# A change to a kernel

A Trainium2 kernel in raw Bass. Each change is traced through the code before it is run; then its result is given, and at the end why.

## The inputs

The reference program's inputs, by name, type and shape:

~~~text
L0_attn_x: float32 [1, 2048, 128]
L0_attn_Wq: float32 [128, 128]
L0_attn_Wk: float32 [128, 128]
L0_attn_Wv: float32 [128, 128]
L0_attn_Wqkv: float32 [384, 128]
L0_attn_bqkv: float32 [384]
L0_attn_Wop: float32 [32, 128]
L0_attn_W2: float32 [1, 32]
L0_attn_b2: float32 [1]
L0_ffn_Wqkv: float32 [6, 128, 3072]
L0_ffn_q_scale: float32 [6, 64]
L0_ffn_k_scale: float32 [6, 64]
L0_ffn_Wo: float32 [6, 1024, 128]
L0_ffn_ln_g: float32 [6, 128]
L0_ffn_ln_b: float32 [6, 128]
L0_ffn_W1: float32 [6, 128, 682]
L0_ffn_b1: float32 [6, 682]
L0_ffn_W2: float32 [6, 341, 128]
L0_ffn_b2: float32 [6, 128]
~~~

## The kernel

This version passes the check below. Parts that the changes do not touch are left out, as marked.

~~~python
from contextlib import ExitStack
import concourse.bass as bass
from concourse import mybir
F32 = mybir.dt.float32
I32 = mybir.dt.int32
BF16 = mybir.dt.bfloat16
ALU = mybir.AluOpType
ACT = mybir.ActivationFunctionType
AX = mybir.AxisListType.X
P = 128
L = 2048
D = 128
HALF = D // 2
TILES = L // P
DEPTH = 6
HEADS = 16
DH = 64
PAIRS = HEADS // 2
INNER = HEADS * DH
WIN = 32
WINS = P // WIN
SLOTS = 2 * WIN
HID = int(D * 4 * 2 / 3)
HCH = (HID + P - 1) // P
CHUNK = [min(P, HID - c * P) for c in range(HCH)]
UNITS = DEPTH * TILES
DUOS = UNITS // 2
W2T = 2 * P
PAD = WIN
# ... lines 30 to 36 stand in the diff
GH = 4
GD = D // GH
LEARNED = 32
WINDOWS = (32.0, 64.0, 128.0, 256.0)
BIG = 1e18
class Step:
    def __init__(self, s, block):
        self.s, self.block = s, block
    def on(self, lag):
        return 0 <= self.s - lag < UNITS
    def unit(self, lag):
        return self.s - lag
    def tiles(self, u):
        return self.block * UNITS + min(max(u + 1, 0), UNITS)
    def duo_on(self, lag):
        return (self.s - lag) % 2 == 0 and 0 <= (self.s - lag) // 2 < DUOS
    def duo(self, lag):
        return (self.s - lag) // 2
    def duos(self, d):
        return self.block * DUOS + min(max(d + 1, 0), DUOS)
# ... lines 57 to 67 left out
def shifts(block, u):
    return block * (UNITS // 3) + u // 3 + 1 if u >= 0 else 0
def duo_col(d):
    return PAD + d % (TILES // 2) * W2T
def duo_layer(d):
    return d // (TILES // 2)
def wait(eng, sem, value):
    if value > 0:
        eng.wait_ge(sem, value)
# ... lines 77 to 79 left out
def build(nc, x, fWqkv, fqs, fks, fWo, fg, fb, fW1, fb1, fW2, fb2,
          aWqT, aWqkvT, abqkT, abv, aWopT, aW2T, ab2,
          c_rope, c_decay, c_mask, c_ident, c_dist, out):
    vo_scr = nc.dram_tensor("vo_scr", (DEPTH, P, HEADS * D), F32, kind="Internal").ap()
    w1_scr = nc.dram_tensor("w1_scr", (DEPTH, P, 2 * HID), F32, kind="Internal").ap()
    ctx = ExitStack()
    with ctx:
        def sb(name, shape, dt=F32):
            return ctx.enter_context(nc.sbuf_tensor(name, shape, dt))
        def sem(name):
            return ctx.enter_context(nc.semaphore(name))
        x_res = sb("x_res", [P, TILES, D])
        stream = sb("stream", [P, PAD + L + 2])
# ... lines 93 to 101 stand in the diff
        ln_g = sb("ln_g", [P, DEPTH])
        ln_b = sb("ln_b", [P, DEPTH])
        b1_in = sb("b1_in", [P, DEPTH, HCH, 2])
        b1 = sb("b1", [P, DEPTH, HCH, 2])
        b2_col = sb("b2_col", [P, DEPTH])
        w_qk = sb("w_qk", [P, 2, 2 * INNER])
        w_vo = sb("w_vo", [P, 2, HEADS, D])
        w_1 = sb("w_1", [P, 2, 2 * HID])
        w_2 = sb("w_2", [P, 2, HCH * D])
# ... lines 111 to 116 left out
        def carve(n):
            a = arena[:, used[0]:used[0] + n]
            used[0] += n
            assert used[0] <= ARENA, used[0]
            return a
        k_t = [carve(PAIRS * (WIN + P)).rearrange("p (c t) -> p c t", c=PAIRS) for _ in range(2)]
        x_win = [carve(2 * D).rearrange("p (k d) -> p k d", k=2) for _ in range(3)]
# ... lines 124 to 130 left out
        prob = carve(HEADS * SLOTS)
        prob_t = carve(INNER)
        g_t = [carve(HEADS * W2T).rearrange("p (h j t) -> p h j t", h=HEADS, j=2) for _ in range(2)]
        xn = carve(W2T)
        xn_t = carve(W2T)
        gelu = carve(HCH * W2T).rearrange("p (c t) -> p c t", c=HCH)
        hid = carve(HCH * W2T).rearrange("p (c t) -> p c t", c=HCH)
        small0 = used[0]
        junk = carve(2 * P)
        ss = carve(2 * HEADS + 2)
        ny = carve(2 * HEADS + 2)
        nu = carve(2 * HEADS + 2)
        rn = [carve(2 * HEADS + 2) for _ in range(2)]
        smax = carve(HEADS)
        ssum = carve(HEADS)
        rsum = carve(HEADS)
        small1 = used[0]
        table = [carve(4 * DH) for _ in range(3)]
# ... lines 149 to 155 stand in the diff
        g_v = carve(L).rearrange("p (t d) -> p t d", d=D)
        g_dist = carve(L)
        g_s = [[carve(L) for _ in range(2)] for _ in range(2)]
        g_pt = [carve(L) for _ in range(GH)]
# ... lines 160 to 175 left out
        G_UNITS = TILES * GH // 2
# ... lines 177 to 185 left out
        def ln_tile(n, t):
            if n == 2:
                c0 = (3 - t // 4) * 512 + t % 4 * D
                return g_dist[:, c0:c0 + D]
            return (ln_scratch, ln_between)[n][:, t * D:(t + 1) * D]
        A = ctx.enter_context(nc.psum_tensor("ps_a", [P, 1024], F32))
        TT = ctx.enter_context(nc.psum_tensor("ps_t", [P, 1024], F32))
        T = [TT[:, n * 512:(n + 1) * 512] for n in range(2)]
        S = ctx.enter_context(nc.psum_tensor("ps_s", [P, 1024], F32))
        H = [ctx.enter_context(nc.psum_tensor(f"ps_h{n}", [P, 512], F32)) for n in range(2)]
        def s_bank(k, e):
            return (A, S)[k % 2][:, e * 512:e * 512 + 512]
        def t_bank(gidx):
            return (T[0], T[1], H[1][:])[gidx % 3]
        def start_bank(g):
            return (T[0], T[1], S[:, 0:512], S[:, 512:1024])[g]
        def post_banks(g):
# ... lines 203 to 210 stand in the diff
        (ln_stats, ln_mv, ln_rstd, ln_norm, ln_ps, ln_lo) = map(
            sem, "ln_stats ln_mv ln_rstd ln_norm ln_ps ln_lo".split())
        post_ps, post_add, stream_in = map(sem, "post_ps post_add stream_in".split())
        fold_in, wvt_ps, wvt_sb, vo_ps, vo_sb, bias_ps, bias_sb, w1g_done, fold_out0, fold_out1 = map(
            sem, "fold_in wvt_ps wvt_sb vo_ps vo_sb bias_ps bias_sb w1g_done fold_out0 fold_out1".split())
        fold_out = (fold_out0, fold_out1)
        (table_ready, proj_q, proj_k, raw_q, raw_k, sq_q, sq_k, t1_q, t1_k, red_q, red_k, sw_q, sw_k, add_q, add_k,
         root_step, root_done, rot_q, rot_k) = map(
            sem, ("table_ready proj_q proj_k raw_q raw_k sq_q sq_k t1_q t1_k red_q red_k sw_q sw_k add_q add_k "
                  "root_step root_done rot_q rot_k").split())
# ... lines 221 to 226 stand in the diff
            sem, "mix_ps y1_ps res1 cen_ps var_done xn_done xnt_ps xnt_sb h_ps gelu_done hid_done y2_ps res2".split())
        (g_qin, g_qin_sb, g_relu_sb, g_q_ps, g_k_ps, g_q_sb, g_k_sb, g_v_ps, g_v_sb) = map(
            sem, "g_qin g_qin_sb g_relu_sb g_q_ps g_k_ps g_q_sb g_k_sb g_v_ps g_v_sb".split())
        g_w2_done, g_hps, g_hsb, g_zps, g_zc, g_thr_done = map(
            sem, "g_w2_done g_hps g_hsb g_zps g_zc g_thr_done".split())
# ... lines 232 to 238 stand in the diff
        block = ctx.enter_context(nc.Block())
        @block.sync
        def _(sp):
            for t0 in range(0, TILES, 4):
                sp.dma_start(x_res[:, t0:t0 + 4, :],
                             x[0].rearrange("(t p) d -> p t d", p=P)[:, t0:t0 + 4, :]).then_inc(x_in, 16)
# ... lines 245 to 248 left out
            def load_w1(layer):
                sp.dma_start(w_1[:, layer % 2, :], fW1[layer]).then_inc(w1_in, 16)
            def load_w2(layer, landed):
                sp.dma_start(w_2[:, layer % 2, :].rearrange("p (c n) -> p c n", c=HCH), fW2[layer]).then_inc(landed, 16)
            def load_qk(layer):
                sp.dma_start(w_qk[:, layer % 2, :], fWqkv[layer][:, 0:2 * INNER]).then_inc(w_in, 16)
                load_w2(layer, w_in)
            def load_folded(layer):
                sp.dma_start(w_vo[:, layer % 2].rearrange("p h n -> p (h n)"), vo_scr[layer]).then_inc(w_in, 16)
                sp.dma_start(w_1[:, layer % 2, :], w1_scr[layer]).then_inc(w_in, 16)
            def load_gain(l0, l1, landed):
                gain = qk_gain[:].rearrange("p l (a h d) -> p l a h d", a=4, h=2)
                for a, src in ((0, fqs), (2, fks)):
                    row = src.rearrange("l (h d) -> l h d", h=2)
                    sp.dma_start(qk_gain[:, l0:l1, a * DH:(a + 1) * DH], src[l0:l1].partition_broadcast(P))\
                      .then_inc(landed, 16)
                    for h in range(2):
                        sp.dma_start(gain[:, l0:l1, a + 1, h, :], row[l0:l1, 1 - h, :].partition_broadcast(P))\
                          .then_inc(landed, 16)
            sp.dma_start(ident[:], c_ident).then_inc(id_in, 16)
# ... lines 269 to 277 stand in the diff
            sp.dma_start(rope[:, 4:TILES, :], c_rope[:, 4:TILES, :]).then_inc(late_in, 16)
            load_gain(1, DEPTH, late_in)
            sp.dma_start(b2_col[:], fb2).then_inc(late_in, 16)
            for c in range(HCH):
                for e in range(2):
                    sp.dma_start(b1_in[0:CHUNK[c], :, c, e],
                                 fb1[:, e * HID + c * P:e * HID + c * P + CHUNK[c]].rearrange("l k -> k l"),
                                 allow_slow_non_contiguous=True)\
                      .then_inc(late_in, 16)
            load_w2(0, late_in)
            def shift_rows(st):
                u = st.unit(0)
                here, above = x_win[u % 3], x_win[(u - 1) % 3]
                sp.wait_ge(xw_sb, st.tiles(u))
                wait(sp, mean_ps, st.tiles(u - 3))
                sp.dma_start(here[WIN:P, 0, :], here[0:P - WIN, 1, :]).then_inc(shifted[u % 3], 16)
                sp.dma_start(here[0:WIN, 0, :], above[P - WIN:P, 1, :]).then_inc(shifted[u % 3], 16)
# ... lines 295 to 300 left out
            def first_stack(st):
# ... lines 302 to 312 left out
                if layer < DEPTH and layer >= 2 and t == 8:
                    sp.wait_ge(y2_ps, (layer - 1) * TILES // 2)
# ... lines 315 to 322 left out
            def second_stack(st):
# ... lines 324 to 328 left out
                if 2 <= layer < DEPTH and t == 8:
                    sp.wait_ge(y2_ps, DUOS + (layer - 1) * TILES // 2)
# ... lines 331 to 337 left out
            for dst, src in ((g_dist, c_dist), (g_w[:, 0:D], aWqT), (g_w[:, D:4 * D], aWqkvT),
# ... lines 339 to 342 left out
                sp.dma_start(dst, src).then_inc(g_win, 16)
# ... lines 344 to 349 left out
            for g in range(4):
                sp.wait_ge(post_add, 4 + g + 1)
                sp.dma_start(out[0].rearrange("(t p) d -> p t d", p=P)[:, 4 * g:4 * g + 4, :],
                             x_res[:, 4 * g:4 * g + 4, :]).then_inc(out_done, 16)
            sp.wait_ge(out_done, 4 * 16)
        @block.gpsimd
        def _(pool):
# ... lines 357 to 370 left out
            def body(st):
                def swap_halves(u, n, raw_s, sw_s):
# ... lines 373 to 375 left out
                    pool.tensor_tensor(swapped.rearrange("p (c d) -> p c d", d=DH),
                                       raw[n].rearrange("p (c d) -> p c d", d=DH),
                                       tab.unsqueeze(1).to_broadcast([P, HEADS, DH]), ALU.mult).then_inc(sw_s, 1)
                def add_swapped(u, n, sw_s, t1_s, add_s):
# ... lines 380 to 382 left out
                    pool.tensor_tensor(r, r, swapped, ALU.add).then_inc(add_s, 1)
                def normalise(u, n, add_s, rot_s):
                    r = rot[n][u % 2].rearrange("p (h d) -> p h d", d=DH)
                    pool.wait_ge(add_s, st.tiles(u))
                    pool.wait_ge(root_done, st.roots(u))
                    pool.tensor_tensor(r, r, rn[u % 2][:, n * HEADS:(n + 1) * HEADS].unsqueeze(2)
                                       .to_broadcast([P, HEADS, DH]), ALU.mult).then_inc(rot_s, 1)
# ... lines 390 to 401 left out
            def zero_blocks():
                pool.memset(arena[:, 0:zeroed], 0.0).then_inc(zero_done, 1)
            zero_blocks()
            pool.wait_ge(misc_done, 1)
            layer_norm_rstd(0)
            pool.wait_ge(gain_in, 16 * GAIN_DMAS)
# ... lines 408 to 410 left out
            pool.wait_ge(halo, UNITS)
            for part in range(1, 7):
                layer_norm_rstd(part)
            pool.wait_ge(g_upd, TILES)
# ... lines 415 to 419 left out
        def _(dve):
# ... lines 421 to 438 left out
            def post(n, g):
                dve.wait_ge(post_ps, 4 * n + g + 1)
                for h, bank in enumerate(post_banks(g)):
                    dst = x_res[:, 4 * g:4 * g + 4, h * HALF:(h + 1) * HALF]
                    last = dve.scalar_tensor_tensor(dst, bank[:, 0:4 * HALF].rearrange("p (t d) -> p t d", t=4),
                                                    0.5, dst, ALU.mult, ALU.add)
                last.then_inc(post_add, 1)
            root_steps = [0]
# ... lines 447 to 481 stand in the diff
                    tab = table[u % 3][:, 2 * n * DH:(2 * n + 1) * DH]
                    dve.wait_ge(raw_s, st.tiles(u))
                    dve.wait_ge(table_ready, st.tiles(u))
                    wait(dve, turned, 2 * st.tiles(u - 2))
                    dve.tensor_tensor(rot[n][u % 2].rearrange("p (h d) -> p h d", d=DH),
                                      A[:].rearrange("p (h d) -> p h d", d=DH),
                                      tab.unsqueeze(1).to_broadcast([P, HEADS, DH]), ALU.mult).then_inc(t1_s, 1)
                def sums(u, n, sq_s, red_s):
                    dve.wait_ge(sq_s, st.tiles(u))
                    dve.tensor_reduce(ss[:, n * HEADS:(n + 1) * HEADS], square[n].rearrange("p (h d) -> p h d", d=DH),
                                      AX, ALU.add).then_inc(red_s, 1)
                def hidden(d, c):
                    k = CHUNK[c]
                    dve.wait_ge(gelu_done, HCH * st.duos(d - 1) + c + 1)
                    wait(dve, y2_ps, st.duos(d - 1))
                    dve.scalar_tensor_tensor(hid[0:k, c, :], H[0][0:k, 0:W2T], b1[0:k, duo_layer(d), c, 0:1],
                                             gelu[0:k, c, :], ALU.add, ALU.mult).then_inc(hid_done, 1)
                u, even = st.unit(0), st.s % 2 == 0
                if even and st.duo_on(8):
                    hidden(st.duo(8), 1)
                if st.on(1) or st.duo_on(7):
                    roots(st)
                if st.s == UNITS + 5:
                    post(st.block, 0)
                    post(st.block, 1)
                if st.on(2):
# ... lines 508 to 520 stand in the diff
                       .then_inc(sub_done, 1)
                if even and st.duo_on(8):
                    hidden(st.duo(8), 2)
                if folded_at(st) and folded_at(st)[1] == 3:
                    fold_bias(folded_at(st)[0])
                if st.on(0):
                    first_part(u, 0, raw_q, qt_ps, t1_q)
                    sums(u, 0, sq_q, red_q)
                if st.on(2):
                    dve.wait_ge(exp_done, st.tiles(v))
                    dve.tensor_reduce(ssum, s3, AX, ALU.add).then_inc(sum_done, 1)
# ... lines 532 to 534 left out
                    dve.tensor_tensor(prob.rearrange("p (h k) -> p h k", k=SLOTS), s3,
                                      rsum.unsqueeze(2).to_broadcast([P, HEADS, SLOTS]), ALU.mult)\
                       .then_inc(prob_done, 1)
                if st.on(0):
                    first_part(u, 1, raw_k, kt_ps, t1_k)
                if not even and st.duo_on(7):
                    hidden(st.duo(7), 0)
                if st.on(2):
# ... lines 543 to 548 stand in the diff
                    post(st.block, 2)
                    if st.block == 0:
                        dve.wait_ge(post_add, 3)
                        layer_norm_stats(1)
                if folded_at(st) and folded_at(st)[1] == 3:
                    fold_gain(folded_at(st)[0])
                if even and st.duo_on(8):
                    d = st.duo(8)
                    c0, b = duo_col(d), duo_layer(d)
                    dve.wait_ge(y2_ps, st.duos(d))
                    lo, hi = stream[0:HALF, c0:c0 + W2T], stream[HALF:P, c0 + 1:c0 + 1 + W2T]
                    dve.scalar_tensor_tensor(lo, H[0][0:HALF, W2T:2 * W2T], b2_col[0:HALF, b:b + 1], lo,
                                             ALU.add, ALU.add)
                    dve.scalar_tensor_tensor(hi, H[0][HALF:P, W2T:2 * W2T], b2_col[HALF:P, b:b + 1], hi,
                                             ALU.add, ALU.add).then_inc(res2, 1)
            def start(n, blk):
                for g in range(4):
                    c0 = PAD + g * 512
                    dve.wait_ge(ln_ps, 4 * n + g + 1)
                    dve.tensor_copy(stream[HALF:P, c0 + 1:c0 + 513], start_bank(g)[HALF:P, :]).then_inc(start_hi, 1)
            def fold_bias(layer):
                if layer == 0:
                    dve.wait_ge(late_in, 16 * LATE_DMAS)
# ... lines 572 to 574 left out
                dve.tensor_tensor(b1[0:CHUNK[2], layer, 2, :], hb[0:CHUNK[2], 2, :], b1_in[0:CHUNK[2], layer, 2, :],
                                  ALU.add).then_inc(bias_sb, 1)
            def fold_gain(layer):
                dve.wait_ge(bias_ps, layer + 1)
                dve.tensor_scalar(w_1[:, layer % 2, :], w_1[:, layer % 2, :], ln_g[:, layer:layer + 1], None,
                                  ALU.mult).then_inc(w1g_done, 1)
            dve.memset(spare[:], 0.0).then_inc(spare_done, 1)
            dve.memset(stream[:, 0:PAD], 0.0)
            dve.memset(stream[HALF:P, PAD:PAD + 1], 0.0).then_inc(stream_in, 1)
            dve.wait_ge(x_in, 64)
            layer_norm_stats(0)
# ... lines 586 to 595 stand in the diff
            layer_norm_stats(2)
            dve.wait_ge(sw_k, UNITS)
            dve.wait_ge(sq_k, UNITS)
            layer_norm(1)
            layer_norm(2)
            dve.wait_ge(g_win, 16 * G_DMAS)
            dve.tensor_reduce(g_w2, ident[:].rearrange("p (g k) -> p g k", g=GH), AX, ALU.add).then_inc(g_w2_done, 1)
            dve.wait_ge(g_w2_done, 1)
            dve.tensor_scalar(g_w2, g_w2, g_w[:, 4 * D + LEARNED:4 * D + LEARNED + 1], None, ALU.mult)\
# ... lines 605 to 610 left out
            def values(g):
                dve.wait_ge(g_v_ps, g + 1)
                dve.tensor_tensor(g_v[:, 4 * g:4 * g + 4, :],
                                  A[:, g % 2 * 512:g % 2 * 512 + 512].rearrange("p (t d) -> p t d", d=D),
                                  g_bv.unsqueeze(1).to_broadcast([P, 4, D]), ALU.add).then_inc(g_v_sb, 1)
# ... lines 616 to 627 left out
            dve.tensor_scalar(g_dx, g_dx, 1.0, None, ALU.add).then_inc(g_zc, 1)
# ... lines 629 to 652 left out
            def mask_rows(n, e):
                t, keys = n // 2, L - n // 2 * P
                h = n % 2 * 2 + e
                dve.tensor_scalar(g_mask[n % 2][e][:, 0:keys], g_dist[:, 0:keys], g_thr[:, t, h:h + 1], -BIG,
                                  ALU.is_gt, ALU.mult).then_inc(g_msk, 1)
# ... lines 658 to 698 left out
        def _(act):
            def body(st):
                def hidden(d, c):
                    k = CHUNK[c]
                    act.wait_ge(h_ps, HCH * st.duos(d - 1) + c + 1)
                    wait(act, hid_done, HCH * st.duos(d - 1))
                    act.activation(gelu[0:k, c, :], H[0][0:k, W2T:2 * W2T], ACT.Gelu,
                                   bias=b1[0:k, duo_layer(d), c, 1:2]).then_inc(gelu_done, 1)
                def keep_raw(u, n, proj_s, sw_s, sq_s, raw_s):
# ... lines 708 to 710 left out
                    dst = raw[n].rearrange("p (c h d) -> p c h d", h=2, d=DH // 2)
                    src = A[:].rearrange("p (c h d) -> p c h d", h=2, d=DH // 2)
                    for h in range(2):
                        last = act.activation(dst[:, :, h, :], src[:, :, 1 - h, :], ACT.Copy)
                    last.then_inc(raw_s, 1)
                def squared(u, n, raw_s, red_s, sq_s):
                    wait(act, red_s, st.tiles(u - 1))
                    act.wait_ge(raw_s, st.tiles(u))
                    act.activation(square[n], raw[n], ACT.Square).then_inc(sq_s, 1)
                def queries(v, n):
# ... lines 721 to 727 stand in the diff
                    wait(act, res2, st.duos(d - 1))
                    wait(act, xnt_ps, st.duos(d - 1))
                    for j in range(2):
                        last = act.activation(xn[:, j * P:(j + 1) * P], H[0][:, j * P:(j + 1) * P], ACT.Copy,
                                              scale=rn[0][:, 2 * HEADS + j:2 * HEADS + j + 1])
                    last.then_inc(xn_done, 1)
                if st.on(0):
# ... lines 735 to 737 left out
                if even and st.duo_on(8):
                    hidden(st.duo(8), 2)
                if st.on(0):
                    squared(u, 0, raw_q, red_q, sq_q)
                if st.on(2):
                    act.wait_ge(sub_done, st.tiles(u - 2))
                    act.activation(S[:], S[:], ACT.Exp).then_inc(exp_done, 1)
                if not even and st.duo_on(7):
                    d = st.duo(7)
# ... lines 747 to 752 stand in the diff
                if st.on(0):
                    keep_raw(u, 1, proj_k, sw_k, sq_k, raw_k)
                if even and st.duo_on(6):
                    d = st.duo(6)
                    act.wait_ge(cen_ps, st.duos(d))
                    wait(act, root_done, st.roots(2 * (d - 1) + 6))
                    for j in range(2):
                        last = act.activation(junk[:, j * P:(j + 1) * P], H[0][:, j * P:(j + 1) * P], ACT.Square,
# ... lines 761 to 766 stand in the diff
                    v = u - 1
                    act.wait_ge(zero_done, st.block + 1)
                    wait(act, scores_ps, st.tiles(v - 2))
                    wait(act, halo, st.tiles(v - 2))
                    for n in range(2):
                        act.wait_ge(kt_ps, 2 * st.tiles(v) - 1 + n)
                        act.activation(k_t[v % 2][:, 4 * n:4 * n + 4, WIN:WIN + P],
                                       T[n].rearrange("p (c t) -> p c t", c=4), ACT.Copy).then_inc(kt_sb, 1)
                if st.on(0):
# ... lines 776 to 795 stand in the diff
                    act.activation(here[:, 0:2], A[:].rearrange("p (w h t) -> p w h t", w=2, t=WIN),
                                   ACT.Copy).then_inc(mean_a, 1)
                    act.activation(here[:, 2:4], TT[:].rearrange("p (w h t) -> p w h t", w=2, t=WIN),
                                   ACT.Copy).then_inc(mean_t, 1)
            def fold(layer, phase):
                if phase == 0:
                    act.wait_ge(wvt_ps, layer + 1)
                    wait(act, vo_ps, 2 * layer)
                    act.activation(f_wvt, TT[:], ACT.Copy).then_inc(wvt_sb, 1)
                elif phase < 3:
                    here = w_vo[:, layer % 2].rearrange("p (e c) n -> p e c n", e=2)
                    half = PAIRS // 2
                    act.wait_ge(vo_ps, 2 * layer + phase)
                    wait(act, fold_out[layer % 2], 32 * (layer // 2))
                    wait(act, y1_ps, (layer - 1) * TILES // 2)
                    act.activation(here[:, :, (phase - 1) * half:phase * half, :],
                                   TT[:].rearrange("p (e c n) -> p e c n", e=2, n=D), ACT.Copy).then_inc(vo_sb, 1)
            def start(n, blk):
                for g in range(4):
                    c0 = PAD + g * 512
                    act.wait_ge(ln_ps, 4 * n + g + 1)
                    act.activation(stream[0:HALF, c0:c0 + 512], start_bank(g)[0:HALF, :], ACT.Copy).then_inc(start_lo, 1)
            start(0, 0)
            steps(0, body)
            def turned(g):
                act.wait_ge(ln_ps, 4 + g + 1)
                act.activation(g_xt[:, g * 512:(g + 1) * 512], ln_bank(1, g), ACT.Copy).then_inc(ln_lo, 1)
# ... lines 823 to 826 left out
            act.wait_ge(halo, UNITS)
# ... lines 828 to 833 left out
            act.wait_ge(g_win, 16 * G_DMAS)
# ... lines 835 to 841 left out
            act.activation(g_h, H[1][:], ACT.Copy).then_inc(g_hsb, 1)
            queries(2)
            act.wait_ge(g_zc, 1)
            act.activation(g_dx, g_dx, ACT.Exp, scale=-1.0).then_inc(g_zc, 1)
            queries(3)
            for n in range(G_UNITS + 2):
                if n >= 3 and n % 2 == 1:
# ... lines 849 to 851 left out
                    act.activation(g_ot, H[0][:, 0:P], ACT.Copy).then_inc(g_otsb, 1)
# ... lines 853 to 872 left out
        def _(pe):
# ... lines 874 to 881 left out
            def post(n, g):
                pe.wait_ge(res2, n * DUOS + DUOS - TILES // 2 + 2 * g + 2)
# ... lines 884 to 889 left out
                for k in range(4):
                    c0 = PAD + (4 * g + k) * P
                    lo, hi = post_banks(g)
# ... lines 893 to 896 left out
            def fold(layer, phase):
# ... lines 898 to 912 left out
                else:
                    pe.wait_ge(w1_in, 16 * (layer + 1))
                    if layer == 0:
                        pe.wait_ge(const_in, 16 * CONST_DMAS)
# ... lines 917 to 929 left out
            def body(st):
# ... lines 931 to 935 left out
                def project(u, part, sem_out):
                    c0 = PAD + u % TILES * P
# ... lines 938 to 942 left out
                def means(v):
                    src = prob_t.rearrange("p (h k t) -> p k h t", h=HEADS, k=2)
                    for k in range(2):
                        for w in range(WINS):
                            r = slice(w * WIN, (w + 1) * WIN)
                            dst = (A, TT)[w // 2][:, w % 2 * 512:(w % 2 + 1) * 512]
                            last = pe.matmul(dst, x_win[v % 3][r, k, :], src[r, k], start=(k == 0), stop=(k == 1))
                    last.then_inc(mean_ps, 1)
                def mixed(d, heads):
                    for h in heads:
                        last = pe.matmul(H[1][:, 0:W2T], w_vo[:, duo_layer(d) % 2, h, :],
# ... lines 954 to 959 stand in the diff
                        pe.wait_ge(hid_done, HCH * st.duos(d - 1) + c)
                    for e in range(2):
                        off = e * HID + c * P
                        last = pe.matmul(H[0][0:k, e * W2T:(e + 1) * W2T], w_1[:, duo_layer(d) % 2, off:off + k],
                                         xn_t, start=True, stop=True)
                    last.then_inc(h_ps, 1)
                u, even = st.unit(0), st.s % 2 == 0
                folded = folded_at(st)
                if st.on(0):
                    if u % TILES == 0:
                        if st.block == 0 and u == 0:
                            pe.wait_ge(w0_in, 16)
                            pe.wait_ge(stream_in, 1)
                        else:
                            pe.wait_ge(w_in, weights_in(st.block, u // TILES))
                    if u >= TILES:
                        pe.wait_ge(res2, st.duos(u // 2 - TILES // 2))
# ... lines 977 to 982 left out
                    if folded:
                        wait(pe, mean_t, st.tiles(u - 3))
                        wait(pe, kt_sb, 2 * st.tiles(u - 2))
                        fold(*folded)
                drained = st.s > UNITS + 1
                if drained and even:
                    pe.wait_ge(prob_done, (st.block + 1) * UNITS)
# ... lines 990 to 992 left out
                if drained and not even:
                    turn_over(S[:, 0:512], 4 if st.s == UNITS + 3 else 12)
                if not even and st.s > UNITS and st.duo_on(5):
                    d = st.duo(5)
                    pe.wait_ge(root_done, st.roots(2 * d + 4))
                    mixed(d, range(8, 12))
                if not even and st.duo_on(7):
                    d = st.duo(7)
                    pe.wait_ge(xn_done, st.duos(d))
# ... lines 1002 to 1007 stand in the diff
                    pe.wait_ge(mean_t, st.tiles(2 * d + 1))
                    wait(pe, res1, st.duos(d - 1))
                    pe.wait_ge(root_done, st.roots(2 * d + 3))
# ... lines 1011 to 1013 left out
                if not even and st.s < UNITS and st.duo_on(5):
                    d = st.duo(5)
                    pe.wait_ge(root_done, st.roots(2 * d + 4))
                    mixed(d, range(8, 12))
                if folded:
                    fold_read(*folded)
                if st.on(1):
                    v = u - 1
# ... lines 1022 to 1027 stand in the diff
                    transposes(rot[0][v % 2], qt_ps)
                if st.on(0):
                    pe.wait_ge(t1_q, st.tiles(u))
                    project(u, 1, proj_k)
                if drained and even and st.duo_on(6):
                    turn_over(S[:, 0:512], 4)
                if even and st.duo_on(6):
# ... lines 1035 to 1047 stand in the diff
                        turn_over(S[:, 0:512], 2)
                    hidden(st.duo(7), 0)
                if st.on(1):
                    pe.wait_ge(rot_k, st.tiles(v))
                    pe.wait_ge(qt_sb, 2 * st.tiles(v))
                    transposes(rot[1][v % 2], kt_ps)
                if even and st.duo_on(4):
                    mixed(st.duo(4), range(4, 8)).then_inc(mix_ps, 1)
                if not even and st.duo_on(5):
                    mixed(st.duo(5), range(12, 16)).then_inc(y1_ps, 1)
                if even and st.duo_on(8):
# ... lines 1059 to 1077 stand in the diff
                    turn_over(S[:, 0:512], 4)
                if not even and st.duo_on(7):
                    hidden(st.duo(7), 1)
                if st.s == UNITS + 3:
                    post(st.block, 0)
                    post(st.block, 1)
                if st.on(2):
                    v = u - 2
                    pe.wait_ge(pt_sb, st.tiles(v))
                    pe.wait_ge(xw_sb, st.tiles(v))
                    pe.wait_ge(shifted[v % 3], 32 * shifts(st.block, v))
                    pe.wait_ge(t1_k, st.tiles(v + 2))
                    pe.wait_ge(kt_sb, 2 * st.tiles(v + 1))
                    wait(pe, mean_a, st.tiles(v - 1))
                    wait(pe, mean_t, st.tiles(v - 1))
# ... lines 1093 to 1109 stand in the diff
                        for c in range(4 * n, 4 * n + 4):
                            for w in range(WINS):
                                for e in range(2):
                                    r = slice(e * DH, (e + 1) * DH)
                                    col = e * 512 + c * SLOTS
                                    last = pe.matmul(S[w * WIN:(w + 1) * WIN, col:col + SLOTS],
                                                     q_t[r, c * P + w * WIN:c * P + (w + 1) * WIN],
                                                     k_t[v % 2][r, c, w * WIN:w * WIN + SLOTS],
                                                     start=False, stop=True, skip_group_check=True)
                    last.then_inc(scores_ps, 1)
            pe.wait_ge(id_in, 16)
# ... lines 1121 to 1133 left out
            pe.wait_ge(g_win, 16 * G_DMAS)
# ... lines 1135 to 1209 left out
            for n in range(G_UNITS + 4):
                groups = g_groups[n - 1] if 1 <= n <= G_UNITS else []
                here = g_chunks[min(n, G_UNITS - 1)][-1][0] + 1
# ... lines 1213 to 1239 left out
def constants():
    import numpy as np
    half = np.arange(0, DH, 2, dtype=np.float32)
# ... lines 1243 to 1247 left out
    scale = base[None, :] ** power[:, None]
# ... lines 1249 to 1252 left out
    decay = np.tile(base ** (P // (WIN // 2)), 4).astype(np.float32)[:, None]
# ... lines 1254 to 1256 left out
    mask = np.where(seen, 0.0, NEG).astype(np.float32)
# ... lines 1258 to 1285 left out
~~~

## The check

Each version is built for the chip and then run in the instruction-level simulator with its race detector on. The run must end, and the outputs must be finite and agree with the reference within bounds. A version can fail by a data race, a semaphore race, a deadlock, NaN or inf, wrong values, a read of memory that it has not written, or a refusal by the build. The simulator fills memory that was never written with NaN and refuses most reads of bytes that still belong to an earlier tile.

## Change 1, to the kernel above

~~~diff
--- before.py
+++ after.py
@@ -30,7 +30,10 @@
 EPS = 1e-5
 QK_SCALE = 8.0
 NEG = -1e30
-MAGIC = float(0x5F3759DF - (1 << 22) - (1 << 31))
+MAGIC = float(0x5F3759DF)
+ROOT_SCALE = 13.337610077832958
+ROOT_A, ROOT_B = -4.242983285433979, 5.267728268699376
+ROOT_C, ROOT_D = -0.9037228865329221, 1.7074410403605584
 FOLD_STEP = 9
 LN_PARTS = ((0, 0, 16), (1, 0, 12), (1, 12, 16), (2, 0, 4), (2, 4, 8), (2, 8, 12), (2, 12, 16))
 STEPS = UNITS + 7
@@ -93,9 +96,8 @@
         spare = sb("spare", [P, P], BF16)
         rope = sb("rope", [P, TILES, 4 * DH])
         qk_gain = sb("qk_gain", [P, DEPTH, 4 * DH])
-        mask = sb("mask", [P, 2, 2, SLOTS], BF16)
+        mask = sb("mask", [P, 2, SLOTS])
         ident = sb("ident", [P, P])
-        ident_b = sb("ident_b", [P, P], BF16)
         center = sb("center", [P, P])
         decay = sb("decay", [P, 1])
         half_pow = sb("half_pow", [P, TILES])
@@ -149,7 +151,6 @@
         f_wv, f_wo, f_wvt = carve(INNER), carve(INNER), carve(INNER)
         used[0] = stage0
         ln_scratch = carve(TILES * D)
-        mask_in = hid.rearrange("p c t -> p (c t)")[:, 0:4 * SLOTS].rearrange("p (e t k) -> p e t k", e=2, t=2)
         used[0] = 0
         g_q = carve(L)
         g_k = carve(L)
@@ -203,8 +204,8 @@
             return ((T[0], T[1]), (A[:, 0:512], A[:, 512:1024]), (T[0], T[1]), (S[:, 0:512], S[:, 512:1024]))[g]
         def ln_bank(n, g):
             return (A[:, 0:512], A[:, 512:1024], T[0], T[1])[g] if n == 1 else start_bank(g)
-        (const_in, gain_in, late_in, id_in, x_in, w0_in, w1_in, w_in, g_win, zero_done, misc_done, cast_done, out_done) = map(
-            sem, "const_in gain_in late_in id_in x_in w0_in w1_in w_in g_win zero_done misc_done cast_done out_done".split())
+        (const_in, gain_in, late_in, id_in, x_in, w0_in, w1_in, w_in, g_win, zero_done, misc_done, center_done, out_done) = map(
+            sem, "const_in gain_in late_in id_in x_in w0_in w1_in w_in g_win zero_done misc_done center_done out_done".split())
         shifted = [sem(f"shifted{n}") for n in range(3)]
         spare_done = sem("spare_done")
         start_lo, start_hi = map(sem, "start_lo start_hi".split())
@@ -221,6 +222,7 @@
         (qt_ps, qt_sb, kt_ps, kt_sb, halo, scores_ps, max_done, sub_done, exp_done, sum_done, rsum_done, prob_done) = map(
             sem, ("qt_ps qt_sb kt_ps kt_sb halo scores_ps max_done sub_done exp_done sum_done rsum_done "
                   "prob_done").split())
+        (primed, masked) = map(sem, "primed masked".split())
         (xw_ps, xw_sb, pt_sb, mean_ps, mean_a, mean_t) = map(
             sem, "xw_ps xw_sb pt_sb mean_ps mean_a mean_t".split())
         (mix_ps, y1_ps, res1, cen_ps, var_done, xn_done, xnt_ps, xnt_sb, h_ps, gelu_done, hid_done, y2_ps, res2) = map(
@@ -232,7 +234,7 @@
         g_sps, g_msk, g_smx, g_nmx, g_exp = map(sem, "g_sps g_msk g_smx g_nmx g_exp".split())
         g_tps, g_pt_sb, g_ops, g_otsb, g_ops2, g_rsd, g_upd = map(
             sem, "g_tps g_pt_sb g_ops g_otsb g_ops2 g_rsd g_upd".split())
-        CONST_DMAS, GAIN_DMAS, LATE_DMAS = 6, 7, 15
+        CONST_DMAS, GAIN_DMAS, LATE_DMAS = 4, 7, 15
         G_DMAS = 7 + GH
         def weights_in(block, layer):
             return 16 * 2 * layer if block == 0 else 16 * (2 * (DEPTH - 1) + 8 + 4 * max(layer - 1, 0))
@@ -269,9 +271,7 @@
             sp.dma_start(w_qk[:, 0, :], fWqkv[0][:, 0:2 * INNER]).then_inc(w0_in, 16)
             sp.dma_start(rope[:, 0:4, :], c_rope[:, 0:4, :]).then_inc(gain_in, 16)
             load_gain(0, 1, gain_in)
-            for dst, src in ((mask_in[:, 0], c_mask[:, 0:2, :]), (mask_in[WIN:P, 1], c_mask[0:P - WIN, 0:2, :]),
-                             (mask_in[0:WIN, 1], c_mask[P - WIN:P, 0:2, :]),
-                             (decay[:], c_decay), (ln_g[:], fg), (ln_b[:], fb)):
+            for dst, src in ((mask[:], c_mask[:, 0:2, :]), (decay[:], c_decay), (ln_g[:], fg), (ln_b[:], fb)):
                 sp.dma_start(dst, src).then_inc(const_in, 16)
             load_fold(0)
             load_w1(0)
@@ -447,35 +447,39 @@
             def roots(st):
                 s = st.unit(1)
                 a, b = (0 if st.on(1) else 2 * HEADS), (2 * HEADS + 2 if st.duo_on(7) else 2 * HEADS)
-                half, t, r = (H[1][:, W2T + n * 64 + a:W2T + n * 64 + b] for n in range(3))
+                scaled, t, r = (H[1][:, W2T + n * 64 + a:W2T + n * 64 + b] for n in range(3))
                 y, u, dst = ny[:, a:b], nu[:, a:b], rn[s % 2][:, a:b]
-                def chained(op):
+                def counted(op):
                     op.then_inc(root_step, 1)
                     root_steps[0] += 1
+                def chained(op):
+                    counted(op)
                     dve.wait_ge(root_step, root_steps[0])
                 if s % 2:
                     wait(dve, y1_ps, st.duos((s - 5) // 2))
                 else:
                     wait(dve, mix_ps, st.duos((s - 4) // 2))
+                if st.duo_on(7):
+                    d = st.duo(7)
+                    dve.wait_ge(var_done, st.duos(d))
+                    wait(dve, xn_done, st.duos(d - 1))
+                    counted(dve.tensor_scalar(H[1][:, W2T + 2 * HEADS:W2T + b], ss[:, 2 * HEADS:b], EPS, ROOT_SCALE,
+                                              ALU.add, ALU.mult))
                 if st.on(1):
                     dve.wait_ge(red_q, st.tiles(s))
                     dve.wait_ge(red_k, st.tiles(s))
                     wait(dve, rot_k, st.tiles(s - 2))
-                    chained(dve.tensor_scalar(H[1][:, W2T:W2T + 2 * HEADS], ss[:, 0:2 * HEADS], 1e-24, 0.5, ALU.max, ALU.mult))
-                if st.duo_on(7):
-                    d = st.duo(7)
-                    dve.wait_ge(var_done, st.duos(d))
-                    wait(dve, xn_done, st.duos(d - 1))
-                    chained(dve.tensor_scalar(H[1][:, W2T + 2 * HEADS:W2T + b], ss[:, 2 * HEADS:b], EPS, 0.5, ALU.add, ALU.mult))
-                chained(dve.tensor_scalar(y.bitcast(I32), half.bitcast(I32), -0.5, MAGIC, ALU.mult, ALU.add))
-                chained(dve.tensor_tensor(t, half, y, ALU.mult))
-                chained(dve.tensor_tensor(t, t, y, ALU.mult))
-                chained(dve.scalar_tensor_tensor(y, t, 1.5, y, ALU.subtract, ALU.mult))
-                chained(dve.tensor_tensor(t, half, y, ALU.mult))
+                    counted(dve.tensor_scalar(H[1][:, W2T:W2T + 2 * HEADS], ss[:, 0:2 * HEADS], 1e-24, ROOT_SCALE,
+                                              ALU.max, ALU.mult))
+                dve.wait_ge(root_step, root_steps[0])
+                chained(dve.tensor_scalar(y.bitcast(I32), scaled.bitcast(I32), -0.5, MAGIC, ALU.mult, ALU.add))
+                chained(dve.tensor_tensor(t, scaled, y, ALU.mult))
                 chained(dve.tensor_tensor(r, t, y, ALU.mult))
-                chained(dve.tensor_scalar(u, r, 1.5, -2.5, ALU.mult, ALU.add))
-                chained(dve.tensor_tensor(t, r, u, ALU.mult))
-                dve.scalar_tensor_tensor(dst, t, 1.875, y, ALU.add, ALU.mult).then_inc(root_done, 1)
+                counted(dve.scalar_tensor_tensor(t, r, ROOT_C, r, ALU.add, ALU.mult))
+                counted(dve.scalar_tensor_tensor(u, r, ROOT_A, r, ALU.add, ALU.mult))
+                dve.wait_ge(root_step, root_steps[0] - 1)
+                chained(dve.scalar_tensor_tensor(y, t, ROOT_D, y, ALU.add, ALU.mult))
+                dve.scalar_tensor_tensor(dst, u, ROOT_B, y, ALU.add, ALU.mult).then_inc(root_done, 1)
             def body(st):
                 s3 = S[:].rearrange("p (h k) -> p h k", k=SLOTS)
                 def first_part(u, n, raw_s, turned, t1_s):
@@ -508,13 +512,6 @@
                     v = u - 2
                     dve.wait_ge(scores_ps, st.tiles(v))
                     dve.tensor_reduce(smax, s3, AX, ALU.max).then_inc(max_done, 1)
-                if even and st.duo_on(6):
-                    d = st.duo(6)
-                    c0 = duo_col(d)
-                    dve.wait_ge(y1_ps, st.duos(d))
-                    lo, hi = stream[0:HALF, c0:c0 + W2T], stream[HALF:P, c0 + 1:c0 + 1 + W2T]
-                    dve.tensor_tensor(lo, H[1][0:HALF, 0:W2T], lo, ALU.add)
-                    dve.tensor_tensor(hi, H[1][HALF:P, 0:W2T], hi, ALU.add).then_inc(res1, 1)
                 if st.on(2):
                     dve.wait_ge(max_done, st.tiles(v))
                     dve.tensor_tensor(s3, s3, smax.unsqueeze(2).to_broadcast([P, HEADS, SLOTS]), ALU.subtract)\
@@ -543,6 +540,13 @@
                     dve.wait_ge(prob_done, st.tiles(v))
                     wait(dve, mean_ps, st.tiles(v - 1))
                     dve.transpose(prob_t, prob).then_inc(pt_sb, 1)
+                if not even and st.duo_on(5):
+                    d = st.duo(5)
+                    c0 = duo_col(d)
+                    dve.wait_ge(y1_ps, st.duos(d))
+                    lo, hi = stream[0:HALF, c0:c0 + W2T], stream[HALF:P, c0 + 1:c0 + 1 + W2T]
+                    dve.tensor_tensor(lo, H[1][0:HALF, 0:W2T], lo, ALU.add)
+                    dve.tensor_tensor(hi, H[1][HALF:P, 0:W2T], hi, ALU.add).then_inc(res1, 1)
                 if st.on(0):
                     sums(u, 1, sq_k, red_k)
                 if st.s == UNITS + 6:
@@ -586,10 +590,7 @@
             layer_norm(0)
             start(0, 0)
             dve.wait_ge(id_in, 16)
-            dve.wait_ge(const_in, 16 * CONST_DMAS)
-            dve.tensor_copy(mask[:], mask_in)
-            dve.tensor_scalar(center[:], ident[:], -1.0 / D, None, ALU.add)
-            dve.tensor_copy(ident_b[:], ident[:]).then_inc(cast_done, 1)
+            dve.tensor_scalar(center[:], ident[:], -1.0 / D, None, ALU.add).then_inc(center_done, 1)
             steps(0, body)
             post(0, 3)
             dve.wait_ge(post_add, 4)
@@ -721,7 +722,21 @@
                     act.wait_ge(qt_ps, 2 * st.tiles(v) - 1 + n)
                     wait(act, scores_ps, st.tiles(v - 1))
                     act.activation(q_t[:, n * 512:(n + 1) * 512], T[n], ACT.Copy).then_inc(qt_sb, 1)
+                def keep_stream(u):
+                    act.wait_ge(xw_ps, st.tiles(u))
+                    wait(act, mean_ps, st.tiles(u - 3))
+                    wait(act, shifted[(u + 1) % 3], 32 * shifts(st.block, u - 2))
+                    if u == 0:
+                        act.wait_ge(zero_done, st.block + 1)
+                    act.activation(x_win[u % 3][:, 1, :], H[0][:, W2T:W2T + D], ACT.Copy).then_inc(xw_sb, 1)
                 u, even = st.unit(0), st.s % 2 == 0
+                if st.on(2):
+                    v = u - 2
+                    here, there = k_t[v % 2], k_t[1 - v % 2]
+                    act.wait_ge(kt_sb, 2 * st.tiles(v))
+                    wait(act, scores_ps, st.tiles(v - 1))
+                    act.activation(there[:, :, 0:WIN], here[:, :, P:P + WIN], ACT.Copy, scale=decay[:, 0:1])\
+                       .then_inc(halo, 1)
                 if not even and st.duo_on(7):
                     d = st.duo(7)
                     act.wait_ge(root_done, st.roots(2 * d + 6))
@@ -747,6 +762,8 @@
                     act.wait_ge(xnt_ps, st.duos(d))
                     wait(act, h_ps, HCH * st.duos(d - 1))
                     act.activation(xn_t, H[0][:, 0:W2T], ACT.Copy).then_inc(xnt_sb, 1)
+                if not even and st.on(0):
+                    keep_stream(u)
                 if st.on(1):
                     queries(u - 1, 0)
                     queries(u - 1, 1)
@@ -761,6 +778,8 @@
                                               scale=float(D) ** -0.5,
                                               accum_out=ss[:, 2 * HEADS + j:2 * HEADS + j + 1])
                     last.then_inc(var_done, 1)
+                if even and st.on(0):
+                    keep_stream(u)
                 if not even and st.duo_on(7):
                     hidden(st.duo(7), 0)
                 if st.on(1):
@@ -776,20 +795,17 @@
                     squared(u, 1, raw_k, red_k, sq_k)
                 if not even and st.duo_on(7):
                     hidden(st.duo(7), 1)
-                if st.on(0):
-                    act.wait_ge(xw_ps, st.tiles(u))
-                    wait(act, mean_ps, st.tiles(u - 3))
-                    wait(act, shifted[(u + 1) % 3], 32 * shifts(st.block, u - 2))
-                    if u == 0:
-                        act.wait_ge(zero_done, st.block + 1)
-                    act.activation(x_win[u % 3][:, 1, :], S[:, 512:512 + D], ACT.Copy).then_inc(xw_sb, 1)
+                if st.on(1):
+                    v = u - 1
+                    if v == 0:
+                        act.wait_ge(primed, st.block + 1)
+                        act.wait_ge(const_in, 16 * CONST_DMAS)
+                    wait(act, prob_done, st.tiles(v - 1))
+                    act.activation(S[:].rearrange("p (h k) -> p h k", k=SLOTS),
+                                   mask[:, min(v % TILES, 1), :].unsqueeze(1).to_broadcast([P, HEADS, SLOTS]),
+                                   ACT.Copy).then_inc(masked, 1)
                 if st.on(2):
                     v = u - 2
-                    here, there = k_t[v % 2], k_t[1 - v % 2]
-                    act.wait_ge(kt_sb, 2 * st.tiles(v))
-                    wait(act, scores_ps, st.tiles(v - 1))
-                    act.activation(there[:, :, 0:WIN], here[:, :, P:P + WIN], ACT.Copy, scale=decay[:, 0:1])\
-                       .then_inc(halo, 1)
                     here = g_t[v // 2 % 2][:, :, v % 2, :].rearrange("p h (w t) -> p w h t", t=WIN)
                     wait(act, y1_ps, st.duos(v // 2 - 2))
                     act.wait_ge(mean_ps, st.tiles(v))
@@ -954,6 +970,12 @@
                                          g_t[d % 2][:, h].rearrange("p j t -> p (j t)"),
                                          start=(h == 0), stop=(h == HEADS - 1))
                     return last
+                def turn_stream(u):
+                    if u == 0:
+                        pe.wait_ge(start_lo, 4 * st.block + 4)
+                        pe.wait_ge(start_hi, 4 * st.block + 4)
+                    c0 = PAD + u % TILES * P
+                    pe.transpose(H[0][:, W2T:W2T + D], stream[:, c0:c0 + P], ident[:]).then_inc(xw_ps, 1)
                 def hidden(d, c):
                     k = CHUNK[c]
                     if c:
@@ -1002,6 +1024,9 @@
                     for j in range(2):
                         last = pe.transpose(H[0][:, j * P:(j + 1) * P], xn[:, j * P:(j + 1) * P], ident[:])
                     last.then_inc(xnt_ps, 1)
+                if not even and st.on(0):
+                    wait(pe, res2, st.duos((u - 9) // 2))
+                    turn_stream(u)
                 if even and st.duo_on(4):
                     d = st.duo(4)
                     pe.wait_ge(mean_a, st.tiles(2 * d + 1))
@@ -1022,6 +1047,10 @@
                     if v == 0:
                         pe.wait_ge(start_lo, 4 * st.block + 4)
                         pe.wait_ge(start_hi, 4 * st.block + 4)
+                        for e in range(2):
+                            last = pe.matmul(S[:, e * 512:(e + 1) * 512], spare[:],
+                                             spare[:].unsqueeze(1).to_broadcast([P, 4, P]), start=True, stop=True)
+                        last.then_inc(primed, 1)
                     pe.wait_ge(rot_q, st.tiles(v))
                     wait(pe, mean_t, st.tiles(v - 2))
                     wait(pe, kt_sb, 2 * st.tiles(v - 1))
@@ -1035,13 +1064,20 @@
                     d = st.duo(6)
                     pe.wait_ge(res1, st.duos(d))
                     wait(pe, hid_done, HCH * st.duos(d - 1))
+                    if d == 0 and st.block == 0:
+                        pe.wait_ge(center_done, 1)
                     for j in range(2):
                         c0 = duo_col(d) + j * P
                         last = pe.matmul(H[0][:, j * P:(j + 1) * P], stream[:, c0:c0 + P], center[:],
                                          start=True, stop=True)
                     last.then_inc(cen_ps, 1)
+                if even and st.on(0):
+                    wait(pe, hid_done, HCH * st.duos((u - 8) // 2))
+                    turn_stream(u)
                 if not even and st.duo_on(7):
                     pe.wait_ge(xnt_sb, st.duos(st.duo(7)))
+                    if st.on(0):
+                        pe.wait_ge(xw_sb, st.tiles(u))
                     if st.block == 0:
                         pe.wait_ge(w1g_done, duo_layer(st.duo(7)) + 1)
                     if st.s == UNITS + 5:
@@ -1059,19 +1095,14 @@
                     d = st.duo(8)
                     pe.wait_ge(hid_done, HCH * st.duos(d))
                     pe.wait_ge(var_done, st.duos(d + 1))
+                    if st.on(0):
+                        pe.wait_ge(xw_sb, st.tiles(u))
                     if st.block == 0 and d == 0:
                         pe.wait_ge(late_in, 16 * LATE_DMAS)
                     for c in range(HCH):
                         last = pe.matmul(H[0][:, W2T:2 * W2T], w_2[0:CHUNK[c], duo_layer(d) % 2, c * D:(c + 1) * D],
                                          hid[0:CHUNK[c], c, :], start=(c == 0), stop=(c == HCH - 1))
                     last.then_inc(y2_ps, 1)
-                if st.on(0):
-                    wait(pe, prob_done, st.tiles(u - 2))
-                    if u == 0:
-                        pe.wait_ge(start_lo, 4 * st.block + 4)
-                        pe.wait_ge(start_hi, 4 * st.block + 4)
-                    c0 = PAD + u % TILES * P
-                    pe.transpose(S[:, 512:512 + D], stream[:, c0:c0 + P], ident[:]).then_inc(xw_ps, 1)
                 if st.s == UNITS + 5:
                     post(st.block, 2)
                 if st.s == UNITS + 5:
@@ -1093,17 +1124,7 @@
                     means(v)
                 if st.on(1):
                     v = u - 1
-                    wait(pe, prob_done, st.tiles(v - 1))
-                    wait(pe, xw_sb, st.tiles(v + 1))
-                    if st.block == 0 and v == 0:
-                        pe.wait_ge(cast_done, 1)
-                    for e in range(2):
-                        for w in range(WINS):
-                            g = (w + e) % WINS
-                            pe.matmul(S[w * WIN:(w + 1) * WIN, e * 512:(e + 1) * 512],
-                                      ident_b[g * WIN:(g + 1) * WIN, g * WIN:(g + 1) * WIN],
-                                      mask[g * WIN:(g + 1) * WIN, e, min(v % TILES, 1):min(v % TILES, 1) + 1, :]
-                                      .to_broadcast([WIN, 8, SLOTS]), start=True, stop=True, skip_group_check=True)
+                    pe.wait_ge(masked, st.tiles(v))
                     wait(pe, halo, st.tiles(v - 1))
                     for n in range(2):
                         pe.wait_ge(kt_sb, 2 * st.tiles(v) - 1 + n)
~~~

### Trace

1. The diff in order.
- Constants: `MAGIC` loses its sign bit; `ROOT_*` are added.
- Buffers: `mask` becomes fp32 `[P, 2, SLOTS]`; `ident_b` and `mask_in` go; `cast_done` becomes `center_done`.
- Semaphores `primed` and `masked` are new; `CONST_DMAS` goes from 6 to 4.
- DVE `roots` is rewritten over `H[1]`, `ny`, `nu`, `rn`.
- `res1` moves from even steps, duo 6, to odd steps, duo 5.
- ACT: `halo` moves to the step's start. The stream copy reads `H[0][:, 256:384]` and moves earlier. ACT now writes the mask into `S`.
- PE: `turn_stream` writes `H[0]`; `primed` matmuls write `S`; the mask matmuls go; waits on `xw_sb` and `center_done` are added.

2. Does `const_in` still count right? The loop now issues mask, decay, ln_g and ln_b, which is 4 DMAs and 64. ACT waits for 64 before its first mask copy at s=1. The halo, which reads `decay`, first runs at s=2, after that wait on the same queue. `fold_gain` reads `ln_g` after `bias_ps`, and PE waited for `const_in` in layer 0. These reads are covered.

3. Does a mask written by ACT survive `start=False`? The Trainium skill says a ScalarE write leaves the has_written bits alone, and a matmul without first_mm adds where they are set. `primed` writes both `S` banks, 512 columns each on 128 partitions, with `start=True`, so the bits are set. The stream transpose no longer lands in `S`. The printed `turn_over(S...)` calls need s > UNITS+1 or s = UNITS+5, while the last scores are at s=UNITS. Block 1 primes again at its v=0. The scores add onto the mask.

4. Is `S` handed over in order? For v=5: ACT waits `prob_done` 5 (units 0 to 4), writes, and increments `masked` to 6. PE waits `masked` 6, then scores. DVE waits `scores_ps` 6. For v=0 ACT waits `primed` 1, and PE passed `start_lo` and `start_hi` at 4 before priming. This handover closes through `masked`.

5. Root values. At r = 1, t + D = (1 - 0.90372) + 1.70744 = 1.80372, and u + B = -3.24298 + 5.26773 = 2.02475. The product is 3.6521, and sqrt(13.33761) = 3.65207. The logarithmic slope is 1.09628/1.80372 - 2.24298/2.02475 = 0.6078 - 1.1078 = -0.5, which cancels the seed's error to first order. The positive magic fits a positive result. With both operands read properly, the polynomial is right.

6. Root ordering. The seed waits for both scaled writes. After counted `t` and `u`, `root_steps[0] - 1` covers `t`, since the DVE queue is strict FIFO. `chained` on `y` then covers `u` before `dst`. No count is short.

7. Root operands. `r` is a slice of `H[1]`, so PSUM. `counted(dve.scalar_tensor_tensor(t, r, ROOT_C, r, ALU.add, ALU.mult))` takes both tensor inputs from PSUM, as does the line for `u`. The Trainium skill, under PSUM, allows a VectorE instruction one PSUM tensor input and says the second reads as zeros with no error. The removed chain always paired a PSUM operand with `ny` or `nu` in SBUF. On silicon this gives t = u = 0 and dst = 5.268 * 1.707 * y = 8.99y instead of 3.65y. Whether the builder refuses it or the simulator models it is not shown.

8. Does the earlier `res1` break anything? At s=2d+5 PE issues `mixed(..., range(12, 16))` with `y1_ps`, and DVE waits for it before reading `H[1]`. PE's next first part at s=2d+6 waits `res1` of that duo. The stream readers at s=2d and 2d+1 precede `y1_ps` on PE. This closes.

9. Does the earlier halo break `k_t`? At s=4, v=2: it waits `kt_sb` 6 and `scores_ps` 2, reads `k_t[0]` columns 128:160 and writes `k_t[1]` columns 0:32. Scores of v=3 wait for `halo` 3. The same step's key copy fills `k_t[1]` from column 32, disjoint from the halo. No cycle appears, as both waited values come from earlier steps.

10. Bytes of `H[0][:, 256:384]`. On odd steps PE waits `res2` of duo (u-9)//2, the last reader. On even steps it waits all `hid_done` of duo (u-8)//2. `hidden(…, 0)` and the y2 matmuls wait `xw_sb` before overwriting. The bytes are ordered, which leaves the bank.

11. Bank `H[0]`, odd step s=15, duo(7)=4. PE runs two transposes into `H[0][:, 0:256]` and increments `xnt_ps` to 5. It then meets only `wait(pe, res2, st.duos((u - 9) // 2))`, duo 3, value 4, already satisfied by an earlier step's work. Then `pe.transpose(H[0][:, W2T:W2T + D], ...)` issues. ACT, once `xnt_ps` is 5, runs `act.activation(xn_t, H[0][:, 0:W2T], ACT.Copy)`. Is there a PE wait on `xnt_sb` between? None; it comes later, before `hidden(st.duo(7), 0)`. The PE write and ACT read share one 2 KiB bank in all four quadrants, unordered. The Trainium skill names this a PSUM collision even at disjoint columns.

12. Even step s=16, duo(6)=5. PE increments `cen_ps` to 6 after writing `H[0][:, 0:256]`, then waits `hid_done` of duo 4 and transposes into `H[0][:, 256:384]`. ACT squares `H[0][:, j * P:(j + 1) * P]` on `cen_ps` 6. Duo 4's `hid_done` says nothing about this read, and `var_done` is waited only before y2. The same gap recurs. The older code guards such sharing: y2 waits `var_done` though its columns differ, and `mixed` waits `root_done` for the other half of `H[1]`.

13. Weighing. The missing order on bank `H[0]` appears at both parities once duos reach lags 6 and 7, independently of data. The two-PSUM operands come earlier, and would be met first if the build refused them, but the skill describes silent zeros. The forecast is a PSUM bank race; a refusal over the operands, or a checker that overlooks both, remains possible.

Verdict before the run: it fails with a data race (chance of passing: 27 in 100).

### Result

The version was refused by the build.

~~~text
AssertionError: scalar_tensor_tensor: in0 and in1 cannot both be in PSUM; an instruction reads at most one non-scalar input from PSUM (copy one to SBUF first)
  line 594, in _: steps(0, body)
  line 82, in steps: body(Step(s, block))
  line 507, in body: roots(st)
  line 478, in roots: counted(dve.scalar_tensor_tensor(t, r, ROOT_C, r, ALU.add, ALU.mult))
~~~

## Trying a fix

Step 7 found this fault. The assertion's `in0` and `in1` are both `r`, a slice of `H[1]`, in the `ROOT_C` line, 478; the `ROOT_A` line repeats it. `r` needs SBUF: `dst` is free after the existing `rot_k` and `xn_done` waits, and one move cures both lines.

~~~diff
--- before.py
+++ after.py
@@ -448,6 +448,7 @@
                 s = st.unit(1)
                 a, b = (0 if st.on(1) else 2 * HEADS), (2 * HEADS + 2 if st.duo_on(7) else 2 * HEADS)
-                scaled, t, r = (H[1][:, W2T + n * 64 + a:W2T + n * 64 + b] for n in range(3))
+                scaled, t = (H[1][:, W2T + n * 64 + a:W2T + n * 64 + b] for n in range(2))
                 y, u, dst = ny[:, a:b], nu[:, a:b], rn[s % 2][:, a:b]
+                r = dst
                 def counted(op):
                     op.then_inc(root_step, 1)
~~~

Both polynomial lines now read SBUF only, and every other line of `roots` has at most one PSUM tensor input. The wait after `y` covers both readers of `r` before `dst` is overwritten, and no count or space changes. The main risk is what the refusal hid: steps 11 and 12 leave `turn_stream` unordered against ACT's reads of bank `H[0]`. A checker that tracks banks would report that, so failure is slightly likelier. Chance of passing: 42 in 100.

The patched version failed with a data race.

~~~text
PsumBankConflict: PSUM bank conflict (core 0): PE WRITE(ps_h0) and the earlier Activation READ(ps_h0) both use PSUM bank 6, partitions 0-31, and nothing orders them: the earlier instruction is Activation instruction #10 and engine PE is only synchronized with Activation instructions through #9. Two engines may not access one 2048-byte PSUM bank within the same 32-partition quadrant at the same time, reads included and whether or not their bytes overlap (here partitions 0-127 on Activation and 0-127 on PE): the bank is one single-ported RAM per partition and the hardware does not arbitrate. On trn2 the NEFF runs to completion and NRT reports TRAINIUM_NC_ERROR_TYPE_PSUM_COLLISION (NRT_EXEC_COMPLETED_WITH_ERR, code 1004), a colliding read can return corrupted data and a colliding Activation or DVE write is mostly dropped; measured for every pairing of a PE write, an Activation read or write and a DVE read or write in one block, clean across quadrants and across banks. Order the two with a semaphore wait, or put them on different banks. (neuron-cc's scheduler fences such pairs, in a pass
~~~

### A second try, on top of the first

The refusal is gone; a second fault it hid shows. PE writes `ps_h0` while the earlier Activation #10, a read, is unordered; PE is synchronized through #9. The message is cut at its end. Counting four `start` copies and step 0's five activations, #10 is likely `keep_stream(0)`, so the write is `turn_stream(1)`. Its `res2` wait is empty at u = 1, and `xw_sb` is waited for only with duos at lags 7 and 8. Step 10 missed that; the change's move into `H[0]` set it off. Steps 11 and 12 found the same slip later: nothing waits for the `xn_t` copy or the squares. This repair orders each transpose after the previous stream copy, `xnt_sb` and `var_done`; waiting before the write keeps the new placement.

~~~diff
--- before.py
+++ after.py
@@ -973,4 +973,5 @@
                     return last
                 def turn_stream(u):
+                    wait(pe, xw_sb, st.tiles(u - 1))
                     if u == 0:
                         pe.wait_ge(start_lo, 4 * st.block + 4)
@@ -1028,4 +1029,6 @@
                 if not even and st.on(0):
                     wait(pe, res2, st.duos((u - 9) // 2))
+                    if st.duo_on(7):
+                        pe.wait_ge(xnt_sb, st.duos(st.duo(7)))
                     turn_stream(u)
                 if even and st.duo_on(4):
@@ -1075,4 +1078,6 @@
                 if even and st.on(0):
                     wait(pe, hid_done, HCH * st.duos((u - 8) // 2))
+                    if st.duo_on(6):
+                        pe.wait_ge(var_done, st.duos(st.duo(6)))
                     turn_stream(u)
                 if not even and st.duo_on(7):
~~~

Every Activation read of bank `H[0]` that can precede a stream transpose is now awaited, the previous copy, the `xn_t` copy and the squares included. In the printed ACT order both `xnt_sb` and `var_done` are raised before that step's `keep_stream`, and their PE inputs are issued earlier, so no cycle appears. The run stopped early, so a later deadlock, a bank conflict in left-out lines or wrong roots could still show; passing is likelier. Chance of passing: 66 in 100.

The patched version passed the check.

The pass confirms that the patched version builds and that the check finds no race in it; it was not run on a chip. The two patches together cure both faults, and the second gives up the stream transpose's overlap with the `xn_t` copy and the squares. No run tested the three waits apart.

"waited for only with duos at lags 7 and 8" is false: the step's `means` part also has `pe.wait_ge(xw_sb, st.tiles(v))`, but for unit s - 2. "nothing waits for the `xn_t` copy or the squares" holds only up to the stream transpose: PE waits for `xnt_sb` and `var_done` later in the same steps. Reading #10 as `keep_stream(0)` counts on left-out lines.

## Why change 1 failed

The deciding rule is the message's own: an instruction reads at most one non-scalar input from PSUM. It is the limit that step 7 gave for VectorE. The removed chain obeyed it: each of its two-tensor operations paired the PSUM operand with `y` or `u`, carved from the SBUF arena.

The second fault breaks the bank rule of step 11: accesses by two engines to one bank and quadrant need an order, whatever their columns. Before the change the stream transpose wrote `S[:, 512:512 + D]`, and `wait(pe, xw_sb, st.tiles(v + 1))` stood before the mask matmuls. The change took that wait away with them. At u=1 that wait had not yet run before the old transpose; there the order came from `pe.wait_ge(t1_q, st.tiles(u))`, whose DVE product waits for ACT's `keep_raw` copies of unit 1, queued after the stream copy of unit 0. The change puts the odd steps' transpose ahead of that wait.

On a chip. The build refuses this version, so no program exists and nothing reaches a chip.

The trace in hindsight. Step 7 found the lines and the rule but left the refusal open, and step 13 ranked the bank race first: "a PSUM bank race". An operand rule visible from the shapes and memory of one instruction can be enforced during construction, before any race can be simulated.

Step 10 closed too soon with "The bytes are ordered": in block 0 the waits it cites start with duo 0, at lag 7, at s=7, and at u=1 nothing printed protects the stream copy's bytes. Step 13 likewise placed the race only "once duos reach lags 6 and 7". The second run reported a conflict on this bank, very likely at u=1.

The gaps of steps 11 and 12 agree with the printed waits, but no run showed them by themselves. The patched version closes them.

To carry over. When a rewritten VectorE chain gives one instruction two tensor inputs, the same intermediate twice included, check that at most one of them is in PSUM, and rank a broken per-instruction operand rule above a race that needs a built program. When a buffer moves to another bank, check its waits from the first step on, before the pipeline is full.
